# Moving the recurrent FFN "thought" chain and the final output stage earlier in the static tick plan of a gated cross-attention kernel

A Trainium2 kernel in raw Bass, reviewed for correctness before it was run.

## The reference

~~~python
import numpy as np
import jax
import jax.numpy as jnp
def _softmax(x, axis=-1):
    return jax.nn.softmax(x, axis=axis)
def _gelu(x):
    return jax.nn.gelu(x, approximate=True)
def _silu(x):
    return jax.nn.silu(x)
def _sigmoid(x):
    return jax.nn.sigmoid(x)
def _layernorm(x, axis=-1, eps=1e-05):
    m = jnp.mean(x, axis=axis, keepdims=True)
    v = jnp.var(x, axis=axis, keepdims=True)
    return (x - m) / jnp.sqrt(v + eps)
def _scatter_add(tgt, idx, src, axis=0):
    return tgt.at[idx].add(src)
def _segment_sum(src, seg, n):
    return jax.ops.segment_sum(src, seg, n)
kernel_name = 'mk_flamingo_gated_d1_seqx_r8_376c1c'
def setup_inputs(seed: int=0):
    np.random.seed(seed)
    _w = jnp.asarray
    def _rec_inputs():
        import jax
        import jax.numpy as jnp
        _rk = jax.random.key(seed)
        x = -0.0002928 + 1 * jax.random.normal(jax.random.fold_in(_rk, 1), (4, 256, 256), jnp.float32)
        _lenS = 256 - jax.random.randint(jax.random.fold_in(_rk, 7), (4,), 0, max(1, 256 // 4) + 1, jnp.int32)
        _lenS2 = 256 - jax.random.randint(jax.random.fold_in(_rk, 8), (4,), 0, max(1, 256 // 4) + 1, jnp.int32)
        _ctx_512P = jax.random.normal(jax.random.fold_in(_rk, 11), (4, 16, 64), jnp.float32)
        _ctx_512c = jax.random.dirichlet(jax.random.fold_in(_rk, 511), 0.3 * jnp.ones((16,), jnp.float32), (4, 256))
        _ctx_512t = jnp.einsum('bsk,bkd->bsd', _ctx_512c, _ctx_512P)
        _ctx_512t = _ctx_512t * jax.lax.rsqrt(jnp.mean(jnp.square(_ctx_512t)) + 1e-12) * 0.953939
        ctx_512 = 0.000227908 + 0.99994 * (_ctx_512t + 0.3 * jax.random.normal(jax.random.fold_in(_rk, 611), (4, 256, 64), jnp.float32))
        _g = jax.random.normal(jax.random.fold_in(_rk, 9001), (2, 1), jnp.float32)
        _g = jnp.sign(_g) * jnp.maximum(jnp.abs(_g), 1.0) + (_g == 0) * 1.0
        g_xattn = _g[0]
        g_ffn = _g[1]
        return (x, ctx_512, g_xattn, g_ffn)
    x, ctx_512, g_xattn, g_ffn = _rec_inputs()
    def _L0_xattn_setup():
        import jax, jax.numpy as jnp
        import numpy as np
        B, S, L = (2, 128, 128)
        DIM_Q, H, K, D_C, D_CQ, R = (256, 16, 128, 64, 192, 64)
        def _rope_tables(seq_len, dim, dtype):
            inv_freq = 1.0 / 10000.0 ** (jnp.arange(0, dim, 2, dtype=dtype) / dim)
            t = jnp.arange(seq_len, dtype=dtype)
            freqs = t[:, None] * inv_freq[None, :]
            sin = jnp.repeat(jnp.sin(freqs), 2, axis=-1)
            cos = jnp.repeat(jnp.cos(freqs), 2, axis=-1)
            return (sin, cos)
        def _rotate_half(x):
            h = x.shape[-1] // 2
            return jnp.concatenate([-x[..., h:], x[..., :h]], axis=-1)
        key = jax.random.key(seed)
        ks = jax.random.split(key, 8)
        s_in = 1.0 / np.sqrt(DIM_Q)
        s_k = 1.0 / np.sqrt(K)
        s_cq = 1.0 / np.sqrt(D_CQ)
        s_c = 1.0 / np.sqrt(D_C)
        return {'hidden_q': jax.random.normal(ks[0], (B, S, DIM_Q), jnp.float32), 'kv_c': jax.random.normal(ks[1], (B, L, D_C), jnp.float32), 'Wq': jax.random.normal(ks[2], (H * K, DIM_Q), jnp.float32) * s_in, 'w_kc_q': jax.random.normal(ks[3], (H, K, D_CQ), jnp.float32) * s_k, 'w_kc_kv': jax.random.normal(ks[4], (H, K, D_C), jnp.float32) * s_k, 'W_qr': jax.random.normal(ks[5], (H, D_CQ, R), jnp.float32) * s_cq / np.sqrt(R), 'W_kr': jax.random.normal(ks[6], (H, D_C, R), jnp.float32) * s_c, 'Wo': jax.random.normal(ks[7], (DIM_Q, H * K), jnp.float32) * s_k}
    _L0_xattn_all = _L0_xattn_setup()
    _L0_xattn_in = {k: v for k, v in _L0_xattn_all.items() if k in ('Wq', 'w_kc_q', 'w_kc_kv', 'W_qr', 'W_kr', 'Wo')}
    del _L0_xattn_all
    def _L0_ffn_setup():
        import jax, jax.numpy as jnp
        import numpy as np
        EPS = 1e-06
        K_STEPS = 4
        USE_GATING = True
        def layer_norm(x, gamma, beta):
            mu = jnp.mean(x, axis=-1, keepdims=True)
            var = jnp.mean(jnp.square(x - mu), axis=-1, keepdims=True)
            return (x - mu) * jax.lax.rsqrt(var + EPS) * gamma + beta
        key = jax.random.key(seed)
        B, L, D, H = (4, 512, 256, 1024)
        ks = jax.random.split(key, 16)
        s = 0.02
        return {'x': jax.random.normal(ks[0], (B, L, D), dtype=jnp.float32), 'in_gamma': jnp.ones((D,), jnp.float32), 'in_beta': jnp.zeros((D,), jnp.float32), 'agg_w': jax.random.normal(ks[1], (D, D), jnp.float32) * s, 'agg_b': jnp.zeros((D,), jnp.float32), 'pn_gamma': jnp.ones((D,), jnp.float32), 'pn_beta': jnp.zeros((D,), jnp.float32), 'd1_w': jax.random.normal(ks[2], (D, H), jnp.float32) * s, 'd1_b': jnp.zeros((H,), jnp.float32), 'd2_w': jax.random.normal(ks[3], (H, D), jnp.float32) * s, 'd2_b': jnp.zeros((D,), jnp.float32), 'bc_w': jax.random.normal(ks[4], (D, D), jnp.float32) * s, 'bc_b': jnp.zeros((D,), jnp.float32), 'gate_w': jax.random.normal(ks[5], (D, D), jnp.float32) * s, 'gate_b': jnp.zeros((D,), jnp.float32), 'out_gamma': jnp.ones((D,), jnp.float32), 'out_beta': jnp.zeros((D,), jnp.float32)}
    _L0_ffn_all = _L0_ffn_setup()
    _L0_ffn_in = {k: v for k, v in _L0_ffn_all.items() if k in ('in_gamma', 'in_beta', 'agg_w', 'agg_b', 'pn_gamma', 'pn_beta', 'd1_w', 'd1_b', 'd2_w', 'd2_b', 'bc_w', 'bc_b', 'gate_w', 'gate_b', 'out_gamma', 'out_beta')}
    del _L0_ffn_all
    return {'x': x, 'ctx_512': ctx_512, 'g_xattn': g_xattn, 'g_ffn': g_ffn, 'L0_xattn_Wq': _L0_xattn_in['Wq'], 'L0_xattn_w_kc_q': _L0_xattn_in['w_kc_q'], 'L0_xattn_w_kc_kv': _L0_xattn_in['w_kc_kv'], 'L0_xattn_W_qr': _L0_xattn_in['W_qr'], 'L0_xattn_W_kr': _L0_xattn_in['W_kr'], 'L0_xattn_Wo': _L0_xattn_in['Wo'], 'L0_ffn_in_gamma': _L0_ffn_in['in_gamma'], 'L0_ffn_in_beta': _L0_ffn_in['in_beta'], 'L0_ffn_agg_w': _L0_ffn_in['agg_w'], 'L0_ffn_agg_b': _L0_ffn_in['agg_b'], 'L0_ffn_pn_gamma': _L0_ffn_in['pn_gamma'], 'L0_ffn_pn_beta': _L0_ffn_in['pn_beta'], 'L0_ffn_d1_w': _L0_ffn_in['d1_w'], 'L0_ffn_d1_b': _L0_ffn_in['d1_b'], 'L0_ffn_d2_w': _L0_ffn_in['d2_w'], 'L0_ffn_d2_b': _L0_ffn_in['d2_b'], 'L0_ffn_bc_w': _L0_ffn_in['bc_w'], 'L0_ffn_bc_b': _L0_ffn_in['bc_b'], 'L0_ffn_gate_w': _L0_ffn_in['gate_w'], 'L0_ffn_gate_b': _L0_ffn_in['gate_b'], 'L0_ffn_out_gamma': _L0_ffn_in['out_gamma'], 'L0_ffn_out_beta': _L0_ffn_in['out_beta']}
def reference(x, ctx_512, g_xattn, g_ffn, L0_xattn_Wq, L0_xattn_w_kc_q, L0_xattn_w_kc_kv, L0_xattn_W_qr, L0_xattn_W_kr, L0_xattn_Wo, L0_ffn_in_gamma, L0_ffn_in_beta, L0_ffn_agg_w, L0_ffn_agg_b, L0_ffn_pn_gamma, L0_ffn_pn_beta, L0_ffn_d1_w, L0_ffn_d1_b, L0_ffn_d2_w, L0_ffn_d2_b, L0_ffn_bc_w, L0_ffn_bc_b, L0_ffn_gate_w, L0_ffn_gate_b, L0_ffn_out_gamma, L0_ffn_out_beta):
    import jax
    import jax.numpy as jnp
    def _L0_xattn_ref(hidden_q, kv_c, Wq, w_kc_q, w_kc_kv, W_qr, W_kr, Wo):
        import jax, jax.numpy as jnp
        import numpy as np
        B, S, L = (2, 128, 128)
        DIM_Q, H, K, D_C, D_CQ, R = (256, 16, 128, 64, 192, 64)
        def _rope_tables(seq_len, dim, dtype):
            inv_freq = 1.0 / 10000.0 ** (jnp.arange(0, dim, 2, dtype=dtype) / dim)
            t = jnp.arange(seq_len, dtype=dtype)
            freqs = t[:, None] * inv_freq[None, :]
            sin = jnp.repeat(jnp.sin(freqs), 2, axis=-1)
            cos = jnp.repeat(jnp.cos(freqs), 2, axis=-1)
            return (sin, cos)
        def _rotate_half(x):
            h = x.shape[-1] // 2
            return jnp.concatenate([-x[..., h:], x[..., :h]], axis=-1)
        b, s, _ = hidden_q.shape
        l = kv_c.shape[1]
        q_hk = (hidden_q @ Wq.T).reshape(b, s, H, K)
        q_big = jnp.einsum('bshk,hkq->bshq', q_hk, w_kc_q)
        sin, cos = _rope_tables(l, D_C, kv_c.dtype)
        kv_rope = kv_c * cos[None] + _rotate_half(kv_c) * sin[None]
        q_r = jnp.einsum('bshq,hqr->bhsr', q_big, W_qr)
        k_r = jnp.einsum('bld,hdr->bhlr', kv_rope, W_kr)
        scores = jnp.einsum('bhsr,bhlr->bhsl', q_r, k_r)
        attn = jax.nn.softmax(scores, axis=-1)
        ctx_c = jnp.einsum('bhsl,bld->bhsd', attn, kv_rope)
        ctx_lat = jnp.einsum('bhsd,hkd->bshk', ctx_c, w_kc_kv)
        out = ctx_lat.reshape(b, s, H * K) @ Wo.T
        return out
    def _L0_ffn_ref(x, in_gamma, in_beta, agg_w, agg_b, pn_gamma, pn_beta, d1_w, d1_b, d2_w, d2_b, bc_w, bc_b, gate_w, gate_b, out_gamma, out_beta):
        import jax, jax.numpy as jnp
        import numpy as np
        EPS = 1e-06
        K_STEPS = 4
        USE_GATING = True
        def layer_norm(x, gamma, beta):
            mu = jnp.mean(x, axis=-1, keepdims=True)
            var = jnp.mean(jnp.square(x - mu), axis=-1, keepdims=True)
            return (x - mu) * jax.lax.rsqrt(var + EPS) * gamma + beta
        x_norm = layer_norm(x, in_gamma, in_beta)
        thought = x_norm[:, -1, :] @ agg_w + agg_b
        for _ in range(K_STEPS):
            t = layer_norm(thought, pn_gamma, pn_beta)
            t = jax.nn.gelu(t @ d1_w + d1_b, approximate=False)
            thought = thought + (t @ d2_w + d2_b)
        broadcast = (thought @ bc_w + bc_b)[:, None, :]
        if USE_GATING:
            gate = jax.nn.sigmoid(x @ gate_w + gate_b)
            out = x + gate * broadcast
        else:
            out = x + broadcast
        return layer_norm(out, out_gamma, out_beta)
    x = x + jnp.tanh(g_xattn[0]) * _L0_xattn_ref(_layernorm(x, axis=-1), ctx_512, L0_xattn_Wq, L0_xattn_w_kc_q, L0_xattn_w_kc_kv, L0_xattn_W_qr, L0_xattn_W_kr, L0_xattn_Wo)
    x = x + jnp.tanh(g_ffn[0]) * _L0_ffn_ref(_layernorm(x, axis=-1), L0_ffn_in_gamma, L0_ffn_in_beta, L0_ffn_agg_w, L0_ffn_agg_b, L0_ffn_pn_gamma, L0_ffn_pn_beta, L0_ffn_d1_w, L0_ffn_d1_b, L0_ffn_d2_w, L0_ffn_d2_b, L0_ffn_bc_w, L0_ffn_bc_b, L0_ffn_gate_w, L0_ffn_gate_b, L0_ffn_out_gamma, L0_ffn_out_beta)
    return x
_drawn_inputs = setup_inputs
def setup_inputs(seed=0):
    import zlib
    import numpy as np
    out = dict(_drawn_inputs(seed))
    spreads = {'L0_ffn_in_gamma': (1.0, 0.2),
     'L0_ffn_in_beta': (0.0, 0.516),
     'L0_ffn_agg_b': (0.0, 0.1),
     'L0_ffn_pn_gamma': (1.0, 0.2),
     'L0_ffn_pn_beta': (0.0, 0.469),
     'L0_ffn_d1_b': (0.0, 0.1),
     'L0_ffn_d2_b': (0.0, 0.1),
     'L0_ffn_bc_b': (0.0, 0.1),
     'L0_ffn_gate_b': (0.0, 0.658),
     'L0_ffn_out_gamma': (1.0, 0.2),
     'L0_ffn_out_beta': (0.0, 0.1)}
    factors = {}
    for name, (base, spread) in spreads.items():
        noise = np.random.default_rng([zlib.crc32(name.encode()), seed]).standard_normal(out[name].shape)
        drawn = base * np.exp(spread * noise) if base else spread * noise
        out[name] = jnp.asarray(drawn.astype(out[name].dtype))
    for name, factor in factors.items():
        out[name] = (out[name] * factor).astype(out[name].dtype)
    return out
~~~

## The kernel before

This version passed the check below.

Parts that the change does not touch are left out, as marked.

~~~python
from contextlib import ExitStack
import concourse.bass as bass
from concourse import mybir
F32 = mybir.dt.float32
F32R = mybir.dt.float32r
BF16 = mybir.dt.bfloat16
ALU = mybir.AluOpType
ACT = mybir.ActivationFunctionType
AX = mybir.AxisListType
P = 128
NB, S, D = 4, 256, 256
H, K, DC, DCQ, R = 16, 128, 64, 192, 64
HID = 1024
STEPS = 4
NU = NB * S // P
KB = D // P
LB = S // P
HG = 4
NG = H // HG
JQ = DCQ // 2
HB = HID // P
EPS_BLOCK, EPS_FFN = 1e-5, 1e-6
PROBS_BUFS = 3
OUT_BUFS = 3
Y_BUFS = 2
W_CHUNKS = 8
PARTS = 3
QB = P // NB
SLAB = (1, 0, 2, 3)
UNIT_START = (0.23, 3.95, 7.94, 11.93, 15.85, 19.98, 24.02, 27.94)
FOLD_A_START, FOLD_B_START = (0.36, 1.47, 1.99, 3.0), (-1.46, 0.47, 1.35, 3.28)
ONCE = {
    "kv_rope": -6.85, "g_tanh": 0.89, ("wkrT", 0): -3.4, ("wkrT", 1): -3.45, ("kvT", 0): -2.4, ("kvT", 1): -1.66,
    ("vecT", 0): 1.76,
}
FOLD_A = {
    ("wkcqT", 0): -4.13, ("wkcqT", 1): -3.73, "qrT": -3.2, "qk": -2.45, "foldAT": -1.91, "foldA": -1.55, "gq": 0.51,
}
FOLD_B = {
    ("woT", 0): 0.53, ("woT", 1): 0.8, "foldB": 3.2,
}
FIRST_PAIR = {
    "x_stats": -23.23, "x_norm": -2.53, "xT": -0.19,
}
PAIR = {
    "x_stats": -8.31, "x_norm": -6.76, "xT": -3.9, "gq": -3.26,
}
GQ_PITCH = 1.1
SMAX_FIRST_PAIR, SMAX = (2.1, 2.2), (1.56, 1.92)
Q_HI_LOAD, SHIFT_T = 5.16, 5.43
SCORE_LAG = 7.0
AFTER = {
    "st": 0.04, "pv": 1.37, ("ctxT", 0): 4.31, ("ctxT", 1): 5.15, "out": 5.95, "y_norm": 6.3, "yT": 6.66,
    "gate": 7.56,
}
AFTER_LAST = {
    "st": 0.41, "pv": 1.47, ("ctxT", 0): 3.08, ("ctxT", 1): 5.2, "out": 5.82, "y_norm": 6.65, "yT": 8.14,
    "gate": 10.77,
}
LAST_PITCH = 0.77
W_PARTS_START, W_PARTS_PITCH = 8.36, 1.01
THOUGHT_START = 26.04
THOUGHT_PITCH = (0.34, 0.38, 0.35, 0.35, 0.23, 0.31, 1.1, 0.34, 0.27, 0.31, 1.06, 0.44,
                 0.28, 0.08, 0.95, 0.01, 0.28, 0.01, 0.34, 0.91, 0.01, 0.01)
FINAL_LAG = (13.75, 21.86, 13.65, 5.68, 16.68, 12.96, 11.12, 16.13)
FINAL_PITCH, FINAL_NORM = 0.8, 1.13
MOVED = {
    ("ctxT", 0): -0.05, ("ctxT", 1): -0.02, ("ctxT", 3): -0.09, ("ctxT", 6): -0.02, ("f_norm", 0): 0.04,
    ("f_norm", 1): -0.14, ("f_norm", 3): -0.04, ("f_norm", 4): 0.33, ("f_norm", 7): 0.35, ("f_pre", 1): 0.13,
    ("f_pre", 3): 0.16, ("f_pre", 6): -0.17, ("f_pre", 7): -0.16, ("foldA", 1): 0.03, ("foldA", 2): 0.52,
    ("foldA", 3): 0.29, ("foldAT", 1): -0.16, ("foldAT", 2): -0.54, ("foldAT", 3): -0.0, ("gate", 1): 0.33,
    ("gate", 2): 1.07, ("gate", 4): -0.17, ("gate", 5): 0.03, ("gate", 7): -1.09, ("gq", 1): 0.21, ("gq", 2): 0.04,
    ("gq", 3): -0.08, ("kvT", 0): 0.31, ("out", 0): -0.51, ("out", 4): -0.12, ("pv", 0): -0.08, ("pv", 1): 0.02,
    ("pv", 2): 0.03, ("pv", 3): -0.01, ("q_hi_load", 1): 0.23, ("q_hi_load", 2): -0.47, ("q_hi_load", 3): 0.14,
    ("q_hi_load", 5): -0.13, ("q_hi_load", 6): -0.4, ("q_hi_load", 7): -1.06, ("qk", 0): 0.1, ("qk", 1): -0.01,
    ("qk", 2): -0.14, ("qk", 3): 0.35, ("qrT", 0): 0.34, ("qrT", 3): 0.15, ("shiftT", 0): 0.09, ("shiftT", 3): 0.02,
    ("shiftT", 6): 0.01, ("shiftT", 7): 0.04, ("smax", 2): 0.32, ("smax", 6): -0.05, ("st", 0): 0.02,
    ("st", 1): -0.05, ("st", 2): -0.57, ("st", 3): 0.11, ("st", 5): 0.63, ("st", 7): 0.01, ("vecT", 0): 0.07,
    ("w_parts", 0): 0.09, ("w_parts", 1): -0.02, ("wkcqT", 0): 0.1, ("wkcqT", 1): -0.03, ("wkcqT", 2): 0.0,
    ("wkrT", 0): -0.01, ("wkrT", 1): 0.11, ("woT", 0): -0.14, ("woT", 1): -0.29, ("woT", 3): -0.05,
    ("woT", 6): 0.14, ("xT", 0): -0.27, ("xT", 1): -0.08, ("xT", 3): 0.05, ("x_norm", 2): -0.02,
    ("x_norm", 5): 0.34, ("x_norm", 6): -0.28, ("x_norm", 7): -0.03, ("x_stats", 0): -1.05, ("x_stats", 1): 0.0,
    ("x_stats", 2): -0.07, ("x_stats", 5): 0.06, ("x_stats", 7): 0.13, ("yT", 0): 0.27, ("yT", 1): 0.03,
    ("yT", 3): -0.04, ("yT", 5): 0.74, ("yT", 6): 0.28, ("y_norm", 1): 0.01, ("y_norm", 2): 0.01,
    ("y_norm", 3): -0.08, ("y_norm", 4): 0.15, ("y_norm", 6): -0.21, ("y_stats", 0): 0.13, ("y_stats", 1): 0.1,
}
def mixed(u):
    return u < NU // 2
def x_tile(u):
    return SLAB[u] if mixed(u) else u
def first_row(u):
    if not mixed(u):
        return 0
    return S - 2 * QB * (1 + u // 2) + QB * (SLAB[u] % 2)
def kv_batch(u, g):
    return g if mixed(u) else u - NU // 2
def smax_order(u):
    return (0, 2, 4, 6, 1, 3, 5, 7) if mixed(u) else (0, 2, 1, 3, 4, 6, 5, 7)
def thought_pieces():
    pieces = [[("c_stats", 0)], [("c_norm", 0), ("thoughtT", 0)], [("agg", 0), ("c_stats", 1)]]
    for k in range(STEPS):
        pieces += [[("c_norm", k + 1), ("thoughtT", k + 1)], [("up", k)], [("down", k)]]
        pieces += [[("downT", k)] + ([("c_stats", k + 2)] if k + 1 < STEPS else [])]
    return pieces + [[("thoughtT", STEPS + 1)], [("bc", 0)], [("bc_rows", 0), ("bc_rows", 1), ("bc_rows", 2)]]
def make_plan():
    at = []
    def put(tick, *entry):
        at.append((tick + MOVED.get(entry[:2], 0), len(at), entry))
    for i in range(2):
        put(ONCE["wkrT", i], "wkrT", i)
    put(ONCE["kv_rope"], "kv_rope")
    put(ONCE["g_tanh"], "g_tanh")
    for i in range(2):
        put(ONCE["kvT", i], "kvT", i)
    put(ONCE["vecT", 0], "vecT", 0)
    for g in range(NG):
        for i in range(2):
            put(FOLD_A_START[g] + FOLD_A["wkcqT", i], "wkcqT", g, i)
        for name in ("qrT", "qk", "foldAT", "foldA"):
            put(FOLD_A_START[g] + FOLD_A[name], name, g)
        for i in range(2):
            put(FOLD_B_START[g] + FOLD_B["woT", i], "woT", 2 * g + i)
        put(FOLD_B_START[g] + FOLD_B["foldB"], "foldB", g)
    for U in range(NU // 2):
        start, pair = (UNIT_START[2 * U], PAIR) if U else (0, FIRST_PAIR)
        for u in (2 * U, 2 * U + 1):
            put(start + pair["x_stats"], "x_stats", u)
            put(start + pair["x_norm"], "x_norm", u)
        put(start + pair["xT"], "xT", U)
        for g in range(NG):
            put(start + g * GQ_PITCH + PAIR["gq"] if U else FOLD_A_START[g] + FOLD_A["gq"], "gq", U, g)
    for u in range(NU):
        for g in range(NG):
            for i in range(2):
                put(UNIT_START[u] + g + (SMAX if u > 1 else SMAX_FIRST_PAIR)[i], "smax", u, smax_order(u)[2 * g + i])
        put(UNIT_START[u] + Q_HI_LOAD, "q_hi_load", u)
        put(UNIT_START[u] + SHIFT_T, "shiftT", u)
        start = UNIT_START[u] + SCORE_LAG
        after, pitch = (AFTER_LAST, LAST_PITCH) if u == NU - 1 else (AFTER, 1)
        for g in range(NG):
            put(start + g * pitch, "st", u, g, 0)
            put(start + g * pitch + after["st"], "st", u, g, 1)
            put(start + g * pitch + after["pv"], "pv", u, g)
        for i in range(2):
            put(start + after["ctxT", i], "ctxT", u, i)
        put(start + after["out"], "out", u)
        put(start + after["out"], "y_stats", u)
        for name in ("y_norm", "yT", "gate"):
            put(start + after[name], name, u)
    for i in range(2 * W_CHUNKS):
        put(W_PARTS_START + W_PARTS_PITCH * i, "w_parts", i // W_CHUNKS, i % W_CHUNKS)
    tick = THOUGHT_START
    for n, piece in enumerate(thought_pieces()):
        for entry in piece:
            put(tick, *entry)
        tick += THOUGHT_PITCH[n]
    for u in range(NU):
        tick = max(tick + FINAL_PITCH, UNIT_START[u] + SCORE_LAG + FINAL_LAG[u])
        put(tick, "f_pre", u)
        put(tick + FINAL_NORM, "f_norm", u)
    return [entry for _, _, entry in sorted(at)]
RINGS = {
    "max_ring": ("wkrT", "qk", "foldAT", "smax"),
    "score_ring": ("wkcqT", "woT", "st"),
    "ctx_ring": ("qrT", "foldB", "pv"),
    "misc_ring": ("kvT", "xT", "vecT", "foldA", "gq", "shiftT", "ctxT", "out", "yT", "gate", "thoughtT", "agg",
                  "up", "down", "downT", "bc", "bc_rows"),
}
SPLIT = ("kvT", "xT", "foldA", "foldB", "gq", "ctxT")
STATS = ("x_stats", "y_stats", "c_stats", "f_pre")
def gated_cross_attention_ffn(nc, t, out):
    plan = make_plan()
    place, turn = {}, {}
    for r, (ring, stages) in enumerate(RINGS.items()):
        for n, entry in enumerate(e for e in plan if e[0] in stages):
            place[entry], turn[entry] = 2 * r + n % 2, n // 2
    def nth(stages):
        return {e: n + 1 for n, e in enumerate(e for e in plan if e[0] in stages)}
    split_n = nth(SPLIT)
    stats_n = nth(STATS)
    x_norm_n, y_norm_n, c_norm_n = nth(("x_norm",)), nth(("y_norm",)), nth(("c_norm",))
    f_norm_n = nth(("f_norm",))
    job = {e: n - 1 for e, n in stats_n.items()}
    jobs = len(job)
    with ExitStack() as ctx:
        def sb(name, shape, dt=F32, stack=ctx):
            return stack.enter_context(nc.sbuf_tensor(name, shape, dt))
        def sem(name):
            return ctx.enter_context(nc.semaphore(name))
        ps = ctx.enter_context(nc.psum_tensor("ps", [P, 8, 512], F32))
        consts = sb("consts", [P, P + 2 * LB * DC])
        ident = consts[:, 0:P]
        rope_cos = consts[:, P:P + LB * DC].rearrange("p (l d) -> p l d", l=LB)
        rope_sin = consts[:, P + LB * DC:P + 2 * LB * DC].rearrange("p (l d) -> p l d", l=LB)
        kv1 = sb("kv1", [P, NB, LB, DC + 1])
        kv_hi2 = sb("kv_hi2", [P, NB, S], F32R)
        kv_lo = sb("kv_lo", [P, NB, S], F32R)
        x = sb("x", [P, NU, D])
        xn = sb("xn", [P, 2, D])
        y = sb("y", [P, Y_BUFS, D])
        xT_hi = sb("xT_hi", [P, KB, 2 * P], F32R)
        xT_lo = sb("xT_lo", [P, KB, 2 * P], F32R)
        A_hi = sb("A_hi", [P, KB, H * DC], F32R)
        A_lo = sb("A_lo", [P, KB, H * DC], F32R)
        B_hi = sb("B_hi", [P, H // 2, D], F32R)
        B_lo = sb("B_lo", [P, H // 2, D], F32R)
        agg_w = sb("agg_w", [P, KB, D])
        bc_w = sb("bc_w", [P, KB, D])
        gate_w = sb("gate_w", [P, KB, D])
        vec_rows = sb("vec_rows", [16, P])
        vecs = sb("vecs", [P, 16])
        agg_b = sb("agg_b", [NB, D])
        d2_b = sb("d2_b", [NB, D])
        bc_b = sb("bc_b", [NB, D])
        gate_b = sb("gate_b", [P, D])
        out_gamma = sb("out_gamma", [P, D])
        out_beta = sb("out_beta", [P, D])
        g_raw = sb("g_raw", [P, 2])
        g_tanh = sb("g_tanh", [P, 2])
        bn6 = sb("bn6", [P, 2, 6])
        mean_var = sb("mean_var", [P, jobs, 2])
        var_eps = sb("var_eps", [P, jobs])
        rstd = sb("rstd", [P, jobs])
        minus_half = sb("minus_half", [P, 1])
        row_max = sb("row_max", [P, 2, H])
        shift = sb("shift", [H, 2, P], F32R)
        prob_sum_inv = sb("prob_sum_inv", [P, HG])
        yT = sb("yT", [P, KB, P])
        last_rows = sb("last_rows", [NB, D])
        thought = sb("thought", [NB, D])
        thought_bias = sb("thought_bias", [NB, D])
        thought_norm = sb("thought_norm", [NB, D])
        thoughtT = sb("thoughtT", [P, KB, NB])
        thoughtT_rest = sb("thoughtT_rest", [P, KB, NB])
        thoughtT_parts = sb("thoughtT_parts", [P, KB, PARTS * NB], BF16)
        hid_sum = sb("hid_sum", [P, HB, NB])
        hid_in = sb("hid_in", [P, HB, NB])
        hid = sb("hid", [P, HB, NB])
        hid_rest = sb("hid_rest", [P, HB, NB])
        hid_parts = sb("hid_parts", [P, HB, PARTS * NB], BF16)
        down_sumT = sb("down_sumT", [P, KB, NB])
        bc4 = sb("bc4", [NB, D])
        q_split = [sb("q_split0", [P, 2 * H * P], F32R)]
        q_hi = sb("q_hi", [P, 2, H * P], F32R)
        stage = ExitStack()
        ctxt = sb("ctxt", [P, NB, LB, DC], F32, stage)
        rope_t = sb("rope_t", [P, LB, DC], F32, stage)
        wkr = sb("wkr", [P, H // 2, R], F32, stage)
        wkrT = sb("wkrT", [R, H * DC], F32, stage)
        wqr = sb("wqr", [JQ, H, 2, R], F32, stage)
        wkcq = sb("wkcq", [P, H, DCQ], F32, stage)
        wkcqT = sb("wkcqT", [JQ, 2, HG, 2, P], F32, stage)
        qrT = sb("qrT", [R, 2, HG * P], F32, stage)
        qk = sb("qk", [P, 2, HG * DC], F32, stage)
        AT = sb("AT", [P, 2, HG // 2, D], F32, stage)
        wq = sb("wq", [P, H, D], F32, stage)
        wo = sb("wo", [P, KB, H * K], F32, stage)
        wkckv = sb("wkckv", [P, H, DC], F32, stage)
        woT = sb("woT", [P, 4, 2, D], F32, stage)
        stage.close()
        q_split.append(sb("q_split1", [P, 2 * H * P], F32R))
        probs = sb("probs", [P, PROBS_BUFS, LB, HG * P])
        ctxn = sb("ctxn", [P, H * DC])
        ctxT_hi = sb("ctxT_hi", [P, H // 2, P], F32R)
        ctxT_lo = sb("ctxT_lo", [P, H // 2, P], F32R)
# ... lines 266 to 771 left out
        def _(pe):
# ... lines 773 to 776 left out
            for e in plan:
# ... lines 778 to 787 left out
                if name == "xT":
                    U = e[1]
# ... lines 790 to 902 left out
                if name == "st":
                    _, u, g, lb = e
                    U = u // 2
# ... lines 906 to 1026 left out
_INS = ["x", "ctx_512", "g_xattn", "g_ffn", "L0_xattn_Wq", "L0_xattn_w_kc_q", "L0_xattn_w_kc_kv", "L0_xattn_W_qr",
# ... lines 1028 to 1044 left out
def kernel(**inputs):
# ... lines 1046 to 1051 left out
    for name, a in {**given, **shape_constants()}.items():
        arrays[f"in_{name}"] = a
        aps[name] = nc.dram_tensor(f"in_{name}", a.shape, mybir.dt.from_np(a.dtype), kind="ExternalInput").ap()
    out = nc.dram_tensor("out_x", (NB, S, D), F32, kind="ExternalOutput").ap()
# ... lines 1056 to 1059 left out
~~~

## The change

The thought recurrence needs only the last token of each batch, and unit 0 already holds those rows, so the chain need not wait until most attention units are done. The change starts it just after unit 0's `y_norm`, at tick 14.6 instead of 26.04. It stretches the pitches by about 1.5 with a floor of 0.3, so the small serial steps fall between attention groups. `FINAL_LAG` is retuned so that `f_pre` and `f_norm` of the first units run while later units are still in attention, which shortens the tail.

~~~diff
--- before.py
+++ after.py
@@ -58,12 +58,11 @@
     "gate": 10.77,
 }
 LAST_PITCH = 0.77
 W_PARTS_START, W_PARTS_PITCH = 8.36, 1.01
-THOUGHT_START = 26.04
-THOUGHT_PITCH = (0.34, 0.38, 0.35, 0.35, 0.23, 0.31, 1.1, 0.34, 0.27, 0.31, 1.06, 0.44,
-                 0.28, 0.08, 0.95, 0.01, 0.28, 0.01, 0.34, 0.91, 0.01, 0.01)
-FINAL_LAG = (13.75, 21.86, 13.65, 5.68, 16.68, 12.96, 11.12, 16.13)
+THOUGHT_START = 14.6
+THOUGHT_PITCH = (0.51, 0.57, 0.52, 0.52, 0.35, 0.46, 1.65, 0.51, 0.41, 0.46, 1.59, 0.66, 0.42, 0.3, 1.42, 0.3, 0.42, 0.3, 0.51, 1.36, 0.3, 0.3)
+FINAL_LAG = (24.3, 22.05, 19.6, 17.1, 15.0, 12.96, 11.12, 16.13)
 FINAL_PITCH, FINAL_NORM = 0.8, 1.13
 MOVED = {
     ("ctxT", 0): -0.05, ("ctxT", 1): -0.02, ("ctxT", 3): -0.09, ("ctxT", 6): -0.02, ("f_norm", 0): 0.04,
     ("f_norm", 1): -0.14, ("f_norm", 3): -0.04, ("f_norm", 4): 0.33, ("f_norm", 7): 0.35, ("f_pre", 1): 0.13,
~~~

## The check

The check is the build for the chip, then a run in the instruction-level simulator with its race detector on. The run must end, and the outputs must be finite and agree with the reference within bounds. The ways it can end:

A. it passes
B. a data race: two accesses to the same memory (SBUF, PSUM or DRAM) that nothing orders, a PSUM bank conflict among them
C. a semaphore race: a wait that different increments can meet, or an increment or clear that is not ordered with a wait and can change what the wait sees
D. deadlock or hang: instructions wait on each other for ever, whether the build finds the cycle, the simulator stops, or the run times out
E. NaN or inf turns up in an output or on the way
F. wrong values: finite, but they differ from the reference by more than the check allows
G. a read of memory that was never written or still holds another tile's data, or an access out of bounds
H. the build refuses the kernel: no space, an operand or instruction that the hardware rules do not allow, or a check of the builder such as low-precision accumulation
I. the chip stops the program with an error

## The review, before the run

Only numbers change, but `return [entry for _, _, entry in sorted(at)]` turns them into program order. The PE block walks `for e in plan`, and the ring places, turns and counters come from the same list. Such a scheme is free of deadlock when every producer stands before its consumer in the plan. The question is therefore whether each dependency still points forward.

**New ticks of the chain.**
- `c_stats 0` is at 14.60, `thoughtT 0` at 15.11 and `agg` at 15.68.
- `thoughtT 1` is at 16.20, `up 0` at 16.72 and `down 0` at 17.07.
- `downT 0` and `c_stats 2` are at 17.53, and `down 3` is at 25.67.
- `bc` is at 27.84 and `bc_rows` at 28.14. The tuple has 22 pitches for 22 pieces.

**Last rows: safe.** `first_row(0)` is 256 - 64 + 32 = 224, so unit 0 holds rows 224 to 255 of every batch. Its `y_norm` is at 0.23 + 7.0 + 6.3 = 13.53, before 14.60.

**Vectors: safe.** `vecT` is at 1.83, far ahead.

**Final stage: safe.** `f_pre` falls at 31.53, 33.00, 34.54, 36.03, 37.85, 39.94, 42.14 and 51.07 before the small `MOVED` shifts. All of these follow `bc_rows` and the unit's own `gate`; the last gate is near 44.6.

**PSUM rings and stats slots: safe in form.** `place`, `turn` and `job` are recomputed from the new plan. Each stats job keeps its own `mean_var` column. No shape, dtype or arithmetic changes.

**Weight parts: doubtful.** `put(W_PARTS_START + W_PARTS_PITCH * i, "w_parts", i // W_CHUNKS, i % W_CHUNKS)` is untouched.
- Half 0 runs from 8.45 to 15.52, so it is complete before `up 0` at 16.72.
- Half 1 runs from 16.42 to 23.49 in steps of 1.01.
- With `HB` and `W_CHUNKS` both 8, half 0 is most naturally `d1_w` and half 1 `d2_w`.
- `down 0` at 17.07 contracts over all of `d2_w`, yet only chunk (1,0) precedes it. Chunks (1,1) to (1,7) come later.
- Before the change `down 0` stood at 27.69, after all sixteen chunks.

The outcome depends on the engine that makes the parts and on how the PE waits; both are in omitted lines. Suppose the PE waits for all of half 1 before `down 0`. It then issues nothing later in the plan until chunk (1,7) is done. The producing engine must reach that chunk without needing later PE work.
- If VectorE makes the parts, a likely earlier job is `smax` of unit 4, at 17.41. That is before chunk (1,1) at 17.43 and needs scores the PE issues after `down 0`.
- If ScalarE makes them, the exponentials of `st` for unit 2, group 3, at 17.37 stand in the way.
- If GpSimd makes them and also does `rstd` or `y_norm`, then `c_stats 2` at 17.53 needs `downT 0`, and `y_norm` of unit 2 at 21.25 needs `out` at 20.89. Both are PE work behind `down 0`.

Each case closes a cycle: PE waits for parts, the parts engine waits for PE. The Trainium skill's page "Debugging Trainium Hangs" names an unsatisfiable set of semaphore waits as a usual cause of a kernel-level hang.

The escape is an engine whose entries before 23.49 are all independent of the PE past 17.07, for example GpSimd with only `x_norm` and parts. A pitch near one chunk per attention group suggests that the parts are threaded through other work, which makes the escape less likely. If the wait was implicit through a later event on the same engine, the result would instead be a race or a read of unwritten parts.

**Numerics.** If it runs, the same sums are taken in the same order within each stage.

Least trust: `down 0` at 17.07 against `w_parts` (1,1) to (1,7).

Chances: A 0.17, B 0.07, C 0.01, D 0.66, E 0.01, F 0.03, G 0.03, H 0.01, I 0.01.

Forecast: D

## The result

The version deadlocked.

~~~text
DeadlockException: Deadlock detected!
simulate(): machine quiescent with 57 timeline(s) still parked — deadlock:
  core 0 I-1187: parked on SemWait { wait: SyncWait { sync_type: semaphore, id: 107, ant_name: Some("full7"), wait_mode: sem_ge_imm, wait_value: Some(19), wait_reg: None }, receive_overhead_ns: 7 }
  core 0 I-1189: parked on DeviceAcquire { device: Engine { engine: DVE, component: WAIT_STAGE }, role: OTHER, parts: DeviceParts { mask: 65535, mode: 0 } }
  core 0 I-1191: parked on DeviceAcquire { device: Engine { engine: DVE, component: WAIT_STAGE }, role: OTHER, parts: DeviceParts { mask: 65535, mode: 0 } }
  core 0 I-1193: parked on DeviceAcquire { device: Engine { engine: DVE, component: WAIT_STAGE }, role: OTHER, parts: DeviceParts { mask: 65535, mode: 0 } }
  core 0 I-134: parked on SemWait { wait: SyncWait { sync_type: semaphore, id: 114, ant_name: Some("free6"), wait_mode: sem_ge_imm, wait_value: Some(20), wait_reg: None }, receive_overhead_ns: 0 }
  core 0 I-2762: parked on DeviceAcquire { device: Engine { engine: PE, component: WAIT_STAGE }, role: OTHER, parts: DeviceParts { mask: 65535, mode: 0 } }
  core 0 I-2762: parked on SemWait { wait: SyncWait { sync_type: semaphore, id: 152, ant_name: Some("w_parts_made"), wait_mode: sem_ge_imm, wait_value: Some(16), wait_reg: None }, receive_overhead_ns: 29 }
  core 0 I-2763: parked on DeviceAcquire { device: Engine { engine: PE, component: WAIT_STAGE }, role: OTHER, parts: DeviceParts { mask: 65535, mode: 0 } }
  core 0 I-2764: parked on DeviceAcquire { device: Engine { engine: PE, component: WAIT_STAGE }, role: OTHER, parts: DeviceParts { mask: 65535, mode: 0 } }
  core 0 I-2765: parked on DeviceAcquire { device: Engine { engine: PE, component: WAIT_STAGE }, role: OTHER, parts: DeviceParts { mask: 65535, mode: 0 } }
  core 0 I-2766: parked on DeviceAcquire { device: Engine { engine: PE, component: WAIT_STAGE }, role: OTHER, parts: DeviceParts { mask: 65535, mode: 0 } }
  core 0 I-2767: parked on DeviceAcquire { device: Engine { engine: PE, component: WAIT_STAGE }, role: OTHER, parts: DeviceParts { mask: 65535, mode: 0 } }
  core 0 I-2768: parked on DeviceAcquire { device: Engine { engine: PE, component: WAIT_STAGE }, role: OTHER, parts: DeviceParts { mask: 65535, mode: 0 } }
  core 0 I-2769: parked on DeviceAcquire { device: Engine { engine: PE, component: WAIT_STAGE }, role: OTHER, parts: DeviceParts { mask: 65535, mode: 0 } }
  core 0 I-2773: parked on DeviceAcquire { device: Engine { engine: PE, component: WAIT_STAGE }, ro
~~~

## The repair

A later version passed the same check. Against the failing version:

~~~diff
--- before.py
+++ after.py
@@ -52,20 +52,20 @@
 AFTER = {
     "st": 0.04, "pv": 1.37, ("ctxT", 0): 4.31, ("ctxT", 1): 5.15, "out": 5.95, "y_norm": 6.3, "yT": 6.66,
     "gate": 7.56,
 }
 AFTER_LAST = {
     "st": 0.41, "pv": 1.47, ("ctxT", 0): 3.08, ("ctxT", 1): 5.2, "out": 5.82, "y_norm": 6.65, "yT": 8.14,
     "gate": 10.77,
 }
 LAST_PITCH = 0.77
-W_PARTS_START, W_PARTS_PITCH = 8.36, 1.01
-THOUGHT_START = 14.6
+W_PARTS_START, W_PARTS_PITCH = 7.6, 0.58
+THOUGHT_START = 15.0
 THOUGHT_PITCH = (0.51, 0.57, 0.52, 0.52, 0.35, 0.46, 1.65, 0.51, 0.41, 0.46, 1.59, 0.66, 0.42, 0.3, 1.42, 0.3, 0.42, 0.3, 0.51, 1.36, 0.3, 0.3)
 FINAL_LAG = (24.3, 22.05, 19.6, 17.1, 15.0, 12.96, 11.12, 16.13)
 FINAL_PITCH, FINAL_NORM = 0.8, 1.13
 MOVED = {
     ("ctxT", 0): -0.05, ("ctxT", 1): -0.02, ("ctxT", 3): -0.09, ("ctxT", 6): -0.02, ("f_norm", 0): 0.04,
     ("f_norm", 1): -0.14, ("f_norm", 3): -0.04, ("f_norm", 4): 0.33, ("f_norm", 7): 0.35, ("f_pre", 1): 0.13,
     ("f_pre", 3): 0.16, ("f_pre", 6): -0.17, ("f_pre", 7): -0.16, ("foldA", 1): 0.03, ("foldA", 2): 0.52,
     ("foldA", 3): 0.29, ("foldAT", 1): -0.16, ("foldAT", 2): -0.54, ("foldAT", 3): -0.0, ("gate", 1): 0.33,
     ("gate", 2): 1.07, ("gate", 4): -0.17, ("gate", 5): 0.03, ("gate", 7): -1.09, ("gq", 1): 0.21, ("gq", 2): 0.04,
~~~

## Why

The fault is an ordering fault in the plan. `THOUGHT_START = 14.6` moves the first `down` ahead of seven of the weight parts it waits for, while `W_PARTS_START, W_PARTS_PITCH = 8.36, 1.01` stays as it was.

**The plan order.**
- The first five pitches sum to 0.51 + 0.57 + 0.52 + 0.52 + 0.35 = 2.47, so `down 0` sits at 17.07.
- Chunk (1,0) is at 8.36 + 8 × 1.01 - 0.02 = 16.42. Chunk (1,1) is at 17.43 and chunk (1,7) at 23.49.
- Nine of the sixteen chunks therefore precede `down 0`, and seven follow it.

**The PE side.** The tool shows I-2762 on the PE parked on `w_parts_made` with wait value 16. Sixteen is 2 × `W_CHUNKS`, so at one increment per chunk all chunks must be made. The first `down` is the natural place for that wait, though its line is left out. Further PE instructions are parked behind it.

**The DVE side.** I-1187 waits for `full7` to reach 19, and the instructions parked just after it name DVE. Place 7 is the odd place of `misc_ring`. Sorting that ring's entries by tick gives, from index 33:
- 33 `ctxT(1,1)` at 16.08
- 34 `thoughtT 1` at 16.20
- 35 `up 0` at 16.72
- 36 `out 1` at 16.90
- 37 `down 0` at 17.07

Index 37 is odd, so `down 0` has place 7 and turn 37 // 2 = 18. A reader that waits for turn + 1 waits for exactly 19. That convention is not printed, but the match is exact: the stuck reader is waiting for the result of `down 0` itself.

**The cycle.** In plan order, DVE's read of `down 0` (17.07) stands before chunks (1,1) to (1,7). If DVE makes those chunks, they are queued behind that read. The PE holds `down 0` until sixteen chunks exist, and DVE, if it makes them, cannot make the tenth until `down 0` is full. Neither can move. If another engine makes the chunks, the cycle runs through that engine, which the cut message does not identify.

The wait for `free6` at 20 fits too. Index 38, `shiftT 3`, is turn 19 of place 6, and its release would be the twentieth. Index 38 lies after `down 0` on the PE. Which engine issues I-134 is not shown.

**The repair.** `W_PARTS_START, W_PARTS_PITCH = 7.6, 0.58` puts chunk (1,7) at 7.6 + 15 × 0.58 - 0.02 = 16.28. All sixteen chunks now precede `down 0`. In plan order, the work that meets the wait for 16 now stands ahead of DVE's read of `down 0`. This restores a forward-pointing plan and keeps the wait, so it is a cure.

`THOUGHT_START = 15.0` moves `down 0` to 17.47. By the arithmetic it is not needed: 16.28 is already below 17.07 (not run alone). By itself it would not help either, since chunk (1,2) would still be at 18.44 (not run). `FINAL_LAG` and `THOUGHT_PITCH` are unchanged by the repair, so they did not have to be undone.

**Not settled.** The engine that makes the parts and the exact line of the PE wait are in omitted code.

## On a chip

The fault should hang a chip as well: the order of the instructions and the semaphore waits make the cycle, not a rule of the checker. This rests on the plan arithmetic, the parked waits in the tool message, and the Trainium skill's page "Debugging Trainium Hangs", which lists unsatisfiable semaphore waits as a cause of kernel-level hangs; no chip run is shown.

## The review in hindsight

The review was right, and the deciding step was "`down 0` at 17.07 contracts over all of `d2_w`, yet only chunk (1,0) precedes it." It came from recomputing ticks for lines the diff did not touch. The conditional "Suppose the PE waits for all of half 1 before `down 0`" matches the parked wait on `w_parts_made` for 16.

One closer link was missed, though the step taken holds: for VectorE the review picked "a likely earlier job is `smax` of unit 4, at 17.41", which clears chunk (1,1) by only 0.02 ticks. It passed over the closer link, the reader of `down 0`'s own PSUM place at 17.07. Indexing `misc_ring` to 37 gives place 7 and turn 18, and so the `full7` wait for 19 that the tool printed. That would have shown a two-party cycle, assuming DVE reads that place and makes the parts.

## What to carry to other kernels

When one tick list fixes the program order of several in-order engines, moving one chain means recomputing the tick of every producer that feeds it, including those the diff leaves alone. For each consumer, count how many producer entries precede it and compare that with the semaphore value it waits for; here nine preceded a wait for sixteen. Then ask whether the missing producers sit, on their engine, behind the consumer's own reader or behind other work that needs the consumer or anything queued after it.
